# A change to a kernel

A Trainium2 kernel in raw Bass. Each change is traced through the code before it is run; then its result is given, and at the end why.

## The inputs

The reference program's inputs, by name, type and shape:

~~~text
x: float32 [8, 512, 512]
ctx_1024: float32 [8, 512, 512]
L0_attn_Wq: float32 [512, 512]
L0_attn_bq: float32 [512]
L0_attn_Wk: float32 [512, 512]
L0_attn_bk: float32 [512]
L0_attn_Wv: float32 [512, 512]
L0_attn_bv: float32 [512]
L0_attn_dist_emb: float32 [1023, 32]
L0_attn_Wo: float32 [512, 512]
L0_attn_bo: float32 [512]
L0_attn_ln_gamma: float32 [512]
L0_attn_ln_beta: float32 [512]
L0_xattn_Wq: float32 [16, 512, 64]
L0_xattn_bq: float32 [16, 64]
L0_xattn_Wk: float32 [16, 512, 64]
L0_xattn_bk: float32 [16, 64]
L0_xattn_Wv: float32 [16, 512, 64]
L0_xattn_bv: float32 [16, 64]
L0_xattn_Wo: float32 [1024, 512]
L0_xattn_bo: float32 [512]
L0_ffn_slot_query: float32 [1, 16, 512]
L0_ffn_d_Wq: float32 [512, 512]
L0_ffn_d_Wk: float32 [512, 512]
L0_ffn_d_Wv: float32 [512, 512]
L0_ffn_d_Wo: float32 [512, 512]
L0_ffn_d_bq: float32 [512]
L0_ffn_d_bk: float32 [512]
L0_ffn_d_bv: float32 [512]
L0_ffn_d_bo: float32 [512]
L0_ffn_c_Wq: float32 [512, 512]
L0_ffn_c_Wk: float32 [512, 512]
L0_ffn_c_Wv: float32 [512, 512]
L0_ffn_c_Wo: float32 [512, 512]
L0_ffn_c_bq: float32 [512]
L0_ffn_c_bk: float32 [512]
L0_ffn_c_bv: float32 [512]
L0_ffn_c_bo: float32 [512]
L0_ffn_e_ln_g: float32 [16, 512]
L0_ffn_e_ln_b: float32 [16, 512]
L0_ffn_e_W1: float32 [16, 512, 2048]
L0_ffn_e_b1: float32 [16, 2048]
L0_ffn_e_Wg: float32 [16, 512, 2048]
L0_ffn_e_bg: float32 [16, 2048]
L0_ffn_e_W2: float32 [16, 2048, 512]
L0_ffn_e_b2: float32 [16, 512]
~~~

## The kernel

This version passes the check below. Parts that the changes do not touch are left out, as marked.

~~~python
import concourse.bass as bass
from concourse import mybir
from contextlib import ExitStack
F32 = mybir.dt.float32
F32R = mybir.dt.float32r
ALU = mybir.AluOpType
ACT = mybir.ActivationFunctionType
AX = mybir.AxisListType
B, S, E = 8, 512, 512
P = 128
T4 = S // P
K4 = E // P
H = 16
D = E // H
HQ = P // D
# ... lines 16 to 31 left out
WIN = 640
SCALE_A = float(D) ** -0.5
BIG = 3.0e38
def self_attention(nc, dr, sem):
    with ExitStack() as ctx:
        def sb(name, shape, dt=F32):
            return ctx.enter_context(nc.sbuf_tensor(name, shape, dt))
        def ps(name, shape):
            return ctx.enter_context(nc.psum_tensor(name, shape, F32))
        xT = sb("a_xT", [P, K4, S])
        wq, wk, wv = (sb(f"a_w{n}", [P, K4, E]) for n in "qkv")
        cols = sb("a_cols", [P, H // HQ, 3])
# ... lines 44 to 62 left out
        bk = sb("a_bk", [P, XP])
        ps_b = ps("a_ps_b", [P, 3 * 512])
        ps_q, ps_k = ps_b[:, 128:128 + WIN], ps_b[:, 128 + WIN:128 + 2 * WIN]
# ... lines 66 to 68 left out
        ps_c = ps("a_ps_c", [P, 512])
# ... lines 70 to 72 left out
        def inside(g):
            return not isinstance(g, int) or 0 <= g < QUADS
        def steps(e, quad):
            for g in (-2, -1, 0):
                quad(g, g % 4)
            with e.Fori(1, QUADS - 7, 8) as g:
# ... lines 79 to 87 left out
        def _(sp):
            def settle():
                sp.sem_inc(sem["a_sp_waited"], 1)
            def write(g, j, h):
                for kind, st in (("q", stage_q), ("k", stage_k)):
                    sp.wait_ge(sem[f"a_{kind}_staged"], NT * g + T4 * h + T4)
                    settle()
# ... lines 95 to 100 left out
            def read(g, j, h):
                sp.wait_ge(sem[f"a_k_written{h % 2}"], 16 * (2 * g + h // 2 + 1))
                settle()
                free = NT * g + T4 * (h - 3)
                if counts(free):
                    sp.wait_ge(sem["a_summed"], free)
                    settle()
                sp.dma_start(rk[h][:, :, :], sheared("k", j, T4 * h, T4)).then_inc(sem[f"a_rk{h}"], 16)
                for half in range(2):
                    if half == 0:
                        sp.wait_ge(sem[f"a_q_written{h % 2}"], 16 * (2 * g + h // 2 + 1))
                        settle()
                    free = NT * g + T4 * (h - 2) + 2 * half + 2
                    if not (isinstance(g, int) and g == 0 and h < 2):
                        sp.wait_ge(sem["a_summed"], free)
                        settle()
                    n = 2 * (h % 2) + half
                    sp.dma_start(rq[n][:, :, :], sheared("q", j, T4 * h + 2 * half, 2)).then_inc(sem[f"a_rq{n}"], 16)
            def store(g, j):
                sp.wait_ge(sem["a_cx_out"], 2 * g + 2)
                settle()
                sp.dma_start(dr["a_ctxT"](g), v[(j + 3) % 4][:, :]).then_inc(sem["a_stored"], 16)
            def store_kv(g, n):
                sp.wait_ge(sem["a_kv_out"], 4 * g + n + 1)
                settle()
                sp.dma_start(dr[("b_k", "b_v")[n % 2]](2 * g + n // 2), kv[n % 2][:, :])\
                    .then_inc(sem[f"a_kv_stored{n % 2}"], 16)
            def quad(g, j):
                for h in range(HQ):
# ... lines 130 to 137 left out
                    if h == 0 and inside(g - 1):
                        store(g - 1, (j - 1) % 4)
            sp.sem_inc(sem["a_stored"], 16)
            for k in range(K4):
                sp.dma_start(xT[:, k, :], dr["xT"](0)[:, k, :]).then_inc(sem[f"a_x_in{k}"], 16)
                sp.dma_start(wq[:, k, :], dr["a_wq"][:, k, :]).then_inc(sem["a_wq_in"], 16)
            sp.dma_start(cols[:, :, :], dr["a_cols"]).then_inc(sem["a_cols_in"], 16)
# ... lines 145 to 160 left out
        def _(pe):
# ... lines 162 to 174 left out
            def turn(g, i):
                n = NT * g + i
                pe.wait_ge(sem["a_normed"], n + 1)
                if counts(n):
                    pe.wait_ge(sem["a_pt_out"], n)
                for r in range(T4):
                    mm = pe.transpose(ps_t[:, r * P:(r + 1) * P], sc[i % SC][:, r * P:(r + 1) * P], ident[:, :])
                mm.then_inc(sem["a_turned"], 1)
            def bands(g, j, i):
# ... lines 184 to 191 left out
                pe.matmul(ps_q[:, 0:384], qs[j % 2][:, h, rows], eq[:, w:w + 384], start=True, stop=True)
                if counts(free):
                    pe.wait_ge(sem["a_k_staged"], free)
                pe.matmul(ps_q[:, 384:WIN], qs[j % 2][:, h, rows], eq[:, w + 384:w + WIN], start=True, stop=True)
# ... lines 196 to 199 left out
            def project_qk(g, j, which, k):
# ... lines 201 to 211 left out
                mm = pe.matmul(ps_c[:, :], (wq, wk)[which][:, k, j * P:(j + 1) * P], xT[:, k, :],
# ... lines 213 to 215 left out
            def project_v(g, j, t):
                if t == 0:
                    pe.wait_ge(sem["a_lo"], 2 * g + 2)
                for k in range(K4):
                    mm = pe.matmul(ps_c[:, t * P:(t + 1) * P], xT[:, k, t * P:(t + 1) * P], wv[:, k, j * P:(j + 1) * P],
# ... lines 221 to 223 left out
            def context(g, j, half):
                pe.wait_ge(sem["a_pt_out"], NT * g + HALF * (half + 1))
                pe.wait_ge(sem["a_v_out"], g + 1)
                if half == 0 and inside(g + 2):
                    pe.wait_ge(sem["a_lo"], 2 * (g + 2) + 1)
                elif half == 0:
                    pe.wait_ge(sem["a_cx_out"], 2 * g)
                elif inside(g + 2):
                    pe.wait_ge(sem["a_v_out"], g + 3)
                else:
                    pe.wait_ge(sem["a_cx_out"], 2 * g + 1)
                for n in range(2):
                    for late in range(2):
                        for hh in range(2):
                            r, h, row = 2 * late + n, 2 * half + hh, D * (2 * late + hh)
                            mm = pe.matmul(ps_c[row:row + D, :], v[j][:, r * P + D * h:r * P + D * (h + 1)],
                                           pt[:, hh, r, :], start=(n == 0), stop=(n == 1))
                mm.then_inc(sem["a_cx_ready"], 1)
# ... lines 242 to 257 left out
            def quad(g, j):
                for i in range(NT):
# ... lines 260 to 272 left out
                    if i == CX_AT[1] and inside(g - 1):
                        context(g - 1, (j - 1) % 4, 1)
                    if i == CX_AT[0] and inside(g):
                        context(g, j, 0)
# ... lines 277 to 280 left out
                    if i >= LAG_A and inside(g):
                        turn(g, i - LAG_A)
                    elif i < LAG_A and inside(g - 1):
                        turn(g - 1, NT + i - LAG_A)
# ... lines 285 to 291 left out
        def _(act):
            def softexp(g, i):
                n = i % SC
                act.wait_ge(sem["a_summed"], NT * g + i + 1)
                act.activation(sc[n][:, :], sc[n][:, :], ACT.Exp, bias=mx[:, n:n + 1], scale=-1.0,
                               accum_out=sm[:, n:n + 1]).then_inc(sem["a_exped"], 1)
            def stage(g, j, i):
                h, t = i // T4, i % T4
                for kind, src, st in (("q", ps_q, stage_q), ("k", ps_k, stage_k)):
# ... lines 301 to 305 left out
            def high(g, j, which):
# ... lines 307 to 310 left out
                act.activation(hi["qk"[which]][:, :], ps_c[:, :], ACT.Identity, bias=cols[:, j, which:which + 1])\
                   .then_inc(sem["a_hi"], 1)
            def load_x(g):
                act.wait_ge(sem["a_v_ready"], g)
                for k in range(K4):
                    act.dma_start(xT[:, k, :], dr["xT"](g)[:, k, :]).then_inc(sem[f"a_x_in{k}"], 16)
            def kv_out(g, j, n):
# ... lines 318 to 320 left out
                if n % 2 == 0:
                    act.activation(kv[n % 2][:, :], ps_o[:, :], ACT.Identity, bias=bk[:, 2 * j + n // 2:2 * j + n // 2 + 1])\
# ... lines 323 to 330 left out
            def quad(g, j):
                for i in range(NT):
# ... lines 333 to 339 left out
                    if i in HI_AT and inside(g + 2):
                        high(g + 2, (j + 2) % 4, HI_AT.index(i))
                    if i == LOAD_AT and j == 2 and inside(g + 2) and not (isinstance(g, int) and g < 0):
                        load_x(g + 2)
# ... lines 344 to 352 left out
        def _(dve):
            def tables():
# ... lines 355 to 357 left out
                for i, dst in enumerate((eq, ek)):
                    x, rest, part = tab[i], tab[2 + i], rk[i][:, 0:2, :].rearrange("p a b -> p (a b)")
                    mask = emask[:, i:i + 1]
# ... lines 361 to 364 left out
                    dve.tensor_scalar(x, top.bitcast(F32), mask, None, ALU.mult).then_inc(sem["a_tab"], 1)
                    dve.wait_ge(sem["a_tab"], n + 3)
                    dve.tensor_scalar(part, rest, mask, None, ALU.mult).then_inc(sem["a_tab"], 1)
# ... lines 368 to 372 left out
            def low(g, j, which):
# ... lines 374 to 378 left out
                dve.scalar_tensor_tensor(lo[n][:, :], ps_c[:, :], cols[:, j, which:which + 1], hi[n][:, :].bitcast(F32),
                                         ALU.add, ALU.subtract).then_inc(sem["a_lo"], 1)
            def stack(g, j, n):
                h, part = STACKS[n]
                if n == 0:
                    dve.wait_ge(sem["a_lo"], 2 * g + 2)
                free = NT * (g - 2) + T4 * h + T4
                if part == 0 and counts(free):
                    dve.wait_ge(sem["a_score"], free)
                dst, kind, block = ((qs, "q", 1), (qs, "q", 3), (ks, "k", 2), (ks, "k", 3))[part]
                dve.tensor_copy(dst[j % 2][D * block:D * block + D, h, :], lo[kind][D * h:D * h + D, :].bitcast(F32))\
                   .then_inc(sem["a_lo_stacked"], 1)
            def v_out(g, j):
# ... lines 392 to 394 left out
                dve.tensor_copy(v[j][:, :], ps_c[:, :]).then_inc(sem["a_v_out"], 1)
# ... lines 396 to 420 left out
            def cx_out(g, j, half):
                rows, others = slice(64 * half, 64 * half + 64), slice(64 - 64 * half, 128 - 64 * half)
                moved = v[(j + 3) % 4]
                dve.wait_ge(sem["a_cx_ready"], 2 * g + half + 1)
                dve.tensor_copy(moved[rows, :], ps_c[others, :]).then_inc(sem["a_cx_moved"], 1)
                dve.wait_ge(sem["a_cx_moved"], 2 * g + half + 1)
                dve.scalar_tensor_tensor(moved[rows, :], ps_c[rows, :], cols[rows, j, 2:3], moved[rows, :],
                                         ALU.add, ALU.add).then_inc(sem["a_cx_out"], 1)
            def quad(g, j):
                for i in range(NT):
# ... lines 431 to 440 left out
                    if i == CX_OUT_AT[1] and inside(g - 1):
                        cx_out(g - 1, (j - 1) % 4, 1)
                    if i == CX_OUT_AT[0] and inside(g):
                        cx_out(g, j, 0)
                    if i == V_OUT_AT and inside(g + 1):
                        v_out(g + 1, (j + 1) % 4)
                    if i in HI_AT and inside(g + 2):
                        low(g + 2, (j + 2) % 4, HI_AT.index(i))
                    for n in range(NT):
                        late = (STACK_TICKS[n] - i) // NT
                        if STACK_TICKS[n] == i + NT * late and inside(g + 2 - late):
                            stack(g + 2 - late, (j + 2 - late) % 4, n)
# ... lines 453 to 456 left out
        def _(pool):
# ... lines 458 to 463 left out
            def stack(g, j, n, normed):
                h, part = STACKS[n]
                if counts(normed):
                    pool.wait_ge(sem["a_normed"], normed)
                    pool.sem_inc(sem["a_pool_waited"], 1)
                if n == 0:
                    pool.wait_ge(sem["a_hi"], 2 * g + 2)
                    pool.sem_inc(sem["a_pool_waited"], 1)
                free = NT * (g - 2) + T4 * h + T4
                if part == 0 and counts(free):
                    pool.wait_ge(sem["a_score"], free)
                    pool.sem_inc(sem["a_pool_waited"], 1)
                dst, kind, block = ((qs, "q", 0), (qs, "q", 2), (ks, "k", 0), (ks, "k", 1))[part]
                pool.tensor_copy(dst[j % 2][D * block:D * block + D, h, :], hi[kind][D * h:D * h + D, :].bitcast(F32))\
                    .then_inc(sem["a_hi_stacked"], 1)
                pool.wait_ge(sem["a_hi_stacked"], NT * g + n + 1)
                pool.sem_inc(sem["a_pool_waited"], 1)
            def quad(g, j):
                for i in range(NT):
# ... lines 483 to 486 left out
                    for n in range(NT):
                        late = (STACK_TICKS[n] - i) // NT
                        if STACK_TICKS[n] == i + NT * late and inside(g + 2 - late):
                            stack(g + 2 - late, (j + 2 - late) % 4, n, NT * g + i)
            steps(pool, quad)
A_SEMS = ["a_" + n for n in ["dve_waited", "pool_waited", "sp_waited", "wq_in", "wk_in", "wv_in", "cols_in", "tables_in",
                             "ident_in", "hi_stacked", "lo_stacked", "q_staged", "k_staged", "cx_out",
# ... lines 494 to 500 left out
def project_norm(nc, dr, sem, z, chunks, affine):
    with ExitStack() as ctx:
        def sb(name, shape, dt=F32):
            return ctx.enter_context(nc.sbuf_tensor(z + name, shape, dt))
# ... lines 505 to 526 left out
        def steps(e, step):
            for s in range(R):
                step(s, s)
            with e.Fori(R, UNITS - R, R) as s:
# ... lines 531 to 536 left out
        def early(s, n):
            return isinstance(s, int) and s < n
        block = ctx.enter_context(nc.Block())
        @block.sync
        def _(sp):
            def settle():
                sp.sem_inc(sem[z + "sp_waited"], 1)
            def load(u, j):
                if not early(u, R):
                    sp.wait_ge(sem[z + "projected"], u - R + 1)
                    settle()
                    sp.wait_ge(sem[z + "biased"], u - R + 1)
                    settle()
                sp.dma_start(cT[j][:, :, :], dr[z + "cT"](u)).then_inc(sem[f"{z}in{j}"], 16)
                sp.dma_start(x[j][:, :], dr[z + "x"](u)).then_inc(sem[f"{z}in{j}"], 16)
            def store(u, j):
                sp.wait_ge(sem[z + "y"], u + 1)
                settle()
                sp.dma_start(dr[z + "y"](u), y[j][:, :]).then_inc(sem[f"{z}stored{j}"], 16)
                sp.wait_ge(sem[z + "yT"], u + 1)
                settle()
                sp.dma_start(dr[z + "yT"](u), yT[j][:, :, :]).then_inc(sem[f"{z}stored{j}"], 16)
            def step(s, j):
                if has(s, 0):
                    load(s, j)
                if has(s, R - 1):
                    store(s - (R - 1), (j + 1) % R)
# ... lines 564 to 576 left out
        def _(pe):
# ... lines 578 to 584 left out
            def turn(u, j):
                pe.wait_ge(sem[z + "y"], u + 1)
                if not early(u, 2):
                    pe.wait_ge(sem[z + "yT"], u - 1)
                for k in range(K4):
                    mm = pe.transpose(ps_y[j % 2][:, k * P:(k + 1) * P], y[j][:, k * P:(k + 1) * P], ident[:, :])
                mm.then_inc(sem[z + "turned"], 1)
            def step(s, j):
                if has(s, 0):
                    project(s, j)
                if has(s, TURN):
                    turn(s - TURN, (j - TURN) % R)
# ... lines 597 to 667 left out
        def _(act):
            def std(u, j, r):
                act.wait_ge(sem[f"{z}var{r}"], u + 1)
                act.activation(st[j][:, r, 8:9], st[j][:, r, 7:8], ACT.Sqrt, bias=eps[:, r:r + 1])\
                   .then_inc(sem[f"{z}std{r}"], 1)
            def norm(u, j, r):
# ... lines 674 to 677 left out
                act.activation(dst[:, :], h[j][:, :], ACT.Identity, bias=st[j][:, r, 10:11],
# ... lines 679 to 685 left out
                    std(s - SHIFT, (j - SHIFT) % R, 1)
                if has(s, SCALES1):
                    norm(s - SCALES1, (j - SCALES1) % R, 1)
            act.wait_ge(sem[z + "eps"], 2)
            steps(act, step)
def norm_sems(z):
    return [z + n for n in ["sp_waited", "pool_waited", "dve_waited", "const_in", "projected", "biased", "biased_h", "y", "yT",
                            "summed", "turned", "shifted", "scaled", "normed", "eps", "bn0", "bn1",
                            "var0", "var1", "std0", "std1", "inv0", "inv1", "scales0", "scales1"]
            + [f"in{j}" for j in range(8)] + [f"stored{j}" for j in range(8)]]
KD = 64
XH = 16
XW = XH * KD
PAIRS = B * (XH // 2)
NP = 2 * T4
XP = XH // 2
SCALE_B = float(KD) ** -0.5
def cross_attention(nc, dr, sem):
    with ExitStack() as ctx:
        def sb(name, shape, dt=F32):
            return ctx.enter_context(nc.sbuf_tensor(name, shape, dt))
# ... lines 707 to 714 stand in the diff
        sc = [[sb(f"b_sc{j}{i}", [P, S]) for i in range(NP)] for j in range(2)]
        mx, sm, inv = ([sb(f"b_{n}{j}", [P, NP]) for j in range(2)] for n in ("mx", "sm", "inv"))
        pt = sb("b_pt", [P, 2, T4, S])
        cx = [sb(f"b_cx{i}", [P, S]) for i in range(2)]
        mask = sb("b_mask", [P, S])
        ident = sb("b_ident", [P, P])
        ps_s = [ps(f"b_ps_s{i}", [P, 512]) for i in range(4)]
        ps_t = [ps(f"b_ps_t{i}", [P, 512]) for i in range(2)]
        ps_q = ps("b_ps_q", [P, 512])
        ps_c = ps("b_ps_c", [P, 512])
        def width(i):
            return (i // 2 + 1) * P
# ... lines 727 to 737 stand in the diff
            return isinstance(n, int) and n < k
        block = ctx.enter_context(nc.Block())
        @block.sync
# ... lines 741 to 757 stand in the diff
                    settle()
                sp.dma_start(kT[j % 2][:, :], dr["b_k"](n)).then_inc(sem[f"b_k_in{j % 2}"], 16)
            def load_v(n, j):
                if not early(n, 2):
                    sp.wait_ge(sem["b_cx_ready"], n - 1)
                    settle()
                sp.dma_start(v[j % 2][:, :, :].rearrange("p t n -> p (t n)"), dr["b_v"](n))\
                    .then_inc(sem[f"b_v_in{j % 2}"], 16)
            def store(n, j):
                sp.wait_ge(sem["b_cx_out"], n + 1)
# ... lines 768 to 801 stand in the diff
                if i == 0:
                    pe.wait_ge(sem["b_q_out"], n + 1)
                    pe.wait_ge(sem[f"b_k_in{j % 2}"], (n - j % 2) * 8 + 16)
                if not (early(n, 1) and i == 0):
                    pe.wait_ge(sem["b_summed"], NP * n + i)
                for t in (i // 2, i // 2 + 1):
                    for h in range(2):
                        r = slice(KD * h, KD * (h + 1))
                        pe.matmul(ps_s[t % 2 * 2 + h][:, 0:width(2 * t)], qT[j % 2][r, t * P:(t + 1) * P],
                                  kT[j % 2][r, 0:width(2 * t)], start=True, stop=True).then_inc(sem["b_score"], 1)
            def turn(n, j, i):
                pe.wait_ge(sem["b_normed"], NP * n + i + 1)
                if not (early(n, 1) and i < 2):
                    pe.wait_ge(sem["b_pt_out"], NP * n + i - 1)
                for r in range(i // 2 + 1):
                    mm = pe.transpose(ps_t[i % 2][:, r * P:(r + 1) * P], sc[j % 2][i][:, r * P:(r + 1) * P], ident[:, :])
                mm.then_inc(sem["b_turned"], 1)
            def context(n, j):
                pe.wait_ge(sem["b_pt_out"], NP * n + NP)
                pe.wait_ge(sem[f"b_v_in{j % 2}"], (n - j % 2) * 8 + 16)
                if not early(n, 1):
                    pe.wait_ge(sem["b_cx_out"], n)
                for r in range(T4):
                    for h in range(2):
                        mm = pe.matmul(ps_c[KD * h:KD * (h + 1), r * P:S], v[j % 2][:, r, KD * h:KD * (h + 1)],
                                       pt[:, h, r, r * P:S], start=(r == 0), stop=(r == T4 - 1))
                mm.then_inc(sem["b_cx_ready"], 1)
            def pair(n, j):
                for i in range(NP):
                    if i in (0, 4) and inside(n):
                        scores(n, j, i)
                    if not early(n, 1):
                        turn(n - 1, (j - 1) % 4, i)
# ... lines 835 to 844 stand in the diff
            def q_out(n, j):
# ... lines 846 to 852 stand in the diff
                               bias=mx[j % 2][:, i:i + 1], scale=-1.0,
                               accum_out=sm[j % 2][:, i:i + 1]).then_inc(sem["b_exped"], 1)
            def cx_out(n, j):
# ... lines 856 to 874 stand in the diff
                c = S - width(i)
                dve.wait_ge(sem["b_score"], NP * n + i + 1)
                if not early(n, 2):
                    dve.wait_ge(sem["b_turned"], NP * (n - 2) + i + 1)
                dve.sem_inc(sem["b_dve_waited"], 1)
                dve.tensor_tensor_reduce(out=sc[j % 2][i][:, 0:width(i)], in0=ps_s[i % 4][:, 0:width(i)],
                                         in1=mask[:, c:S], scale=-SCALE_B, scalar=BIG, op0=ALU.add, op1=ALU.min,
                                         accum_out=mx[j % 2][:, i:i + 1]).then_inc(sem["b_summed"], 1)
            def invert(n, j, i):
                dve.wait_ge(sem["b_exped"], NP * n + i + 1)
                dve.reciprocal(inv[j % 2][:, i:i + 1], sm[j % 2][:, i:i + 1]).then_inc(sem["b_inverse"], 1)
            def pt_out(n, i):
                h, t = i % 2, i // 2
                dve.wait_ge(sem["b_turned"], NP * n + i + 1)
                if i == 0 and not early(n, 1):
                    dve.wait_ge(sem["b_cx_ready"], n)
                dve.tensor_copy(pt[:, h, 0:t + 1, t * P:(t + 1) * P],
                                ps_t[i % 2][:, 0:width(i)].rearrange("p (r n) -> p r n", n=P))\
                   .then_inc(sem["b_pt_out"], 1)
            def pair(n, j):
                for half in (0, 4):
                    if inside(n):
                        for i in range(half, half + 4):
                            add_max(n, j, i)
                    for i in range(half, half + 4):
                        if not early(n, 1):
                            pt_out(n - 1, i)
# ... lines 902 to 908 stand in the diff
            def norm(n, j, i):
                pool.wait_ge(sem["b_inverse"], NP * n + i + 1)
                pool.sem_inc(sem["b_pool_waited"], 1)
                pool.tensor_scalar(sc[j % 2][i][:, 0:width(i)], sc[j % 2][i][:, 0:width(i)], inv[j % 2][:, i:i + 1],
                                   None, ALU.mult).then_inc(sem["b_normed"], 1)
            with pool.Fori(0, PAIRS, 2) as n:
                for j in range(2):
# ... lines 916 to 922 stand in the diff
HS = H * NS
SB = NS * B
SCALE_F = float(D) ** -0.5
def loop(e, n, step, lag):
    for s in range(2):
        step(s, s)
    with e.Fori(2, n - 2, 2) as s:
        for j in range(2):
            step(s + j, j)
    for s in range(n - 2, n + lag):
        step(s, s % 2)
def inside(s, lag, n):
    return not isinstance(s, int) or 0 <= s - lag < n
def early(s, n):
    return isinstance(s, int) and s < n
def norm_and_slots(nc, dr, sem, first):
    with ExitStack() as ctx:
        def sb(name, shape, dt=F32):
            return ctx.enter_context(nc.sbuf_tensor("f_" + name, shape, dt))
        def ps(name, shape):
            return ctx.enter_context(nc.psum_tensor("f_" + name, shape, F32))
# ... lines 944 to 952 left out
        bias = sb("bias", [P, E])
# ... lines 954 to 962 left out
        cols = sb("cols", [P, 3, K4])
# ... lines 964 to 968 left out
        wq, wkT = (mixed[:, 2 * i:2 * i + 2, :, :].rearrange("p b k n -> p (b k n)").rearrange("p (k n) -> p k n", k=K4)
                   for i in range(2))
        o, h = x[0], x[1]
        cx = x[2][:, :].rearrange("p (k n) -> p k n", k=K4)
# ... lines 973 to 981 left out
        def _(sp):
            def settle():
                sp.sem_inc(sem["f_sp_waited"], 1)
            def load(u):
                if u >= CT:
                    sp.wait_ge(sem["f_projected"], u - CT + 1)
                    settle()
                if u >= R:
                    sp.wait_ge(sem["f_y"], u - R + 1)
                    settle()
                sp.dma_start(cT[u % CT][:, :, :], dr["nb_cT"](u)).then_inc(sem[f"f_in{u % R}"], 16)
                sp.dma_start(x[u % R][:, :], dr["nb_x"](u)).then_inc(sem[f"f_in{u % R}"], 16)
            def store(b):
                sp.wait_ge(sem["f_y"], T4 * b + T4)
                settle()
                sp.dma_start(dr["x2_out"](b), y[b % 2][:, :, :]).then_inc(sem[f"f_stored{b % 2}"], 16)
                sp.wait_ge(sem["f_yT"], T4 * b + T4)
                settle()
                sp.dma_start(dr["x2T_out"](b), yT[b % 2][:, :, :]).then_inc(sem[f"f_stored{b % 2}"], 16)
# ... lines 1001 to 1003 left out
            sp.dma_start(bias[:, :], dr["nb_bo"]).then_inc(sem["f_bias_in"], 16)
# ... lines 1005 to 1007 left out
            for tile, n in ((wq, "d_wq"), (sqT[:, :, :], "sqT"), (cols[:, :, :], "d_cols"), (wkT, "d_wkT")):
                sp.dma_start(tile, dr[n]).then_inc(sem["f_setup_in"], 16)
            for u in range(CT, UNITS):
# ... lines 1011 to 1019 left out
                if u == UNITS // 2 + 6:
                    sp.dma_start(first["bias"][:, :, :, :], dr["e_bias"]).then_inc(sem["d_const_in"], 16)
                if u % T4 == 2 and u >= 2 * T4:
                    store((u - 2 * T4) // T4)
            for b in range(B - 2, B):
                store(b)
            sp.wait_ge(sem["f_o"], 2)
            settle()
# ... lines 1028 to 1032 left out
        def _(pe):
# ... lines 1034 to 1040 left out
            def turn(u):
                pe.wait_ge(sem["f_y"], u + 1)
                if u:
                    pe.wait_ge(sem["f_yT"], u)
                for k in range(K4):
                    mm = pe.transpose(ps_y[:, k * P:(k + 1) * P], y[u // T4 % 2][:, u % T4, k * P:(k + 1) * P], ident[:, :])
                mm.then_inc(sem["f_turned"], 1)
            def queries():
                pe.wait_ge(sem["f_setup_in"], 64)
                for m in range(K4):
                    for k in range(K4):
                        mm = pe.matmul(ps_m[:, 0, m * NS:(m + 1) * NS], wq[:, k, m * P:(m + 1) * P], sqT[:, k, :],
                                       start=(k == 0), stop=(k == K4 - 1))
                mm.then_inc(sem["f_q_ready"], 1)
            def folded():
                pe.wait_ge(sem["f_qd"], 1 + K4 * HQ)
                for m in range(K4):
                    mm = pe.matmul(ps_m[64 * (m % 2):64 * (m % 2) + 64, 1, m // 2:m // 2 + 1],
                                   qd[:, m, :, :].rearrange("p h s -> p (h s)"), cols[:, 1, m:m + 1],
# ... lines 1060 to 1097 left out
            for s in range(STEPS):
# ... lines 1099 to 1106 left out
                if 0 <= s - 2 < UNITS:
                    turn(s - 2)
# ... lines 1109 to 1125 left out
            for m in range(K4):
                mm = pe.matmul(ps_s[:, 1, :], cx[:, m, :], wo[:, m, :], start=(m == 0), stop=(m == K4 - 1))
# ... lines 1128 to 1133 left out
        def _(pool):
            pool.wait_ge(sem["f_bias_in"], 16)
            for u in range(UNITS):
                pool.wait_ge(sem[f"f_in{u % R}"], 32 * (u // R) + 32)
                pool.sem_inc(sem["f_pool_waited"], 1)
                pool.tensor_tensor(x[u % R][:, :], x[u % R][:, :], bias[:, :], ALU.add).then_inc(sem["f_biased"], 1)
        @block.vector
        def _(dve):
# ... lines 1142 to 1171 left out
            def spread():
# ... lines 1173 to 1175 left out
                for m in range(K4):
                    for hh in range(HQ):
                        r = slice(D * hh, D * (hh + 1))
                        dve.tensor_scalar(qd[r, m, hh, :], ps_m[r, 0, m * NS:(m + 1) * NS], cols[r, 0, m:m + 1], None,
# ... lines 1180 to 1230 left out
            for m in range(K4):
                ins = dve.tensor_scalar(cx[:, m, :], ps_s[:, 0, m * SB:(m + 1) * SB], cols[:, 2, m:m + 1], None, ALU.add)
# ... lines 1233 to 1249 left out
        def _(act):
            def std(u):
                act.wait_ge(sem["f_var"], u + 1)
                act.activation(st[u % R][:, 8:9], st[u % R][:, 7:8], ACT.Sqrt, bias=eps[:, :]).then_inc(sem["f_std"], 1)
            def norm(u):
# ... lines 1255 to 1259 left out
                act.activation(y[b % 2][:, t, :], x[u % R][:, :], ACT.Identity, bias=st[u % R][:, 10:11],
                               scale=st[u % R][:, 9:10]).then_inc(sem["f_y"], 1)
            def softexp(b):
                j = b % 2
                for i in range(2):
                    act.wait_ge(sem["f_max"], 2 * b + i + 1)
                    act.activation(sc[j][:, i, :], sc[j][:, i, :], ACT.Exp, bias=sm[j][:, i, 0:1], scale=-1.0,
# ... lines 1267 to 1285 left out
            act.activation(ns[:, 8:9], ns[:, 7:8], ACT.Sqrt, bias=eps[:, :]).then_inc(sem["f_o_std"], 1)
F_SEMS = ["f_" + n for n in ["sp_waited", "pool_waited", "dve_waited", "const_in", "bias_in", "setup_in", "end_in",
                             "projected", "biased", "summed", "bn", "var", "std", "inv", "scales", "y", "turned", "yT",
                             "q_ready", "qd", "cb_ready", "cb", "a_ready", "a", "scored", "scaled", "max", "exped",
                             "sum_inv", "probs", "probs_turned", "pt", "mixed", "mixed_out", "cx_ready", "cx", "o_ready",
# ... lines 1291 to 1295 left out
def experts(nc, dr, sem, first):
    with ExitStack() as ctx:
        def sb(name, shape, dt=F32):
            return ctx.enter_context(nc.sbuf_tensor("d_" + name, shape, dt))
# ... lines 1300 to 1304 left out
        hT, bias, ident = first["hT"], first["bias"], first["ident"]
# ... lines 1306 to 1316 left out
        def _(sp):
            def settle():
                sp.sem_inc(sem["d_sp_waited"], 1)
            def step(e, j):
                if not early(e, 2):
                    sp.wait_ge(sem["d_wide"], 2 * e - 3)
                    settle()
                if not early(e, 1):
                    sp.dma_start(w1[j][:, :, :], dr["w1"](e)).then_inc(sem[f"d_w1_in{j}"], 16)
                if not early(e, 2):
                    sp.wait_ge(sem["d_wide"], 2 * e - 2)
                    settle()
                if not early(e, 1):
                    sp.dma_start(wg[j][:, :, :], dr["wg"](e)).then_inc(sem[f"d_wg_in{j}"], 16)
                if not early(e, 2):
                    sp.wait_ge(sem["d_narrow"], e - 1)
                    settle()
# ... lines 1334 to 1365 left out
        def _(dve):
            def step(e, j):
# ... lines 1368 to 1374 left out
                for i in range(2):
                    dve.wait_ge(sem["d_turned"], 2 * e + i + 1)
                    dve.tensor_tensor(act_in[:, i, :, :],
                                      ps_t[:, i, :].rearrange("p (n r) -> p n r", r=32)[:, :, 0:B],
                                      bias[:, e, i, :].unsqueeze(2).to_broadcast([P, FC, B]), ALU.add)\
# ... lines 1380 to 1423 left out
def slots_to_tokens(nc, dr, sem):
    with ExitStack() as ctx:
        def sb(name, shape, dt=F32):
            return ctx.enter_context(nc.sbuf_tensor("e_" + name, shape, dt))
# ... lines 1428 to 1430 left out
        cols = sb("cols", [P, 3, K4])
# ... lines 1432 to 1440 left out
        xT = [sb(f"xT{i}", [P, K4, S]) for i in range(2)]
# ... lines 1442 to 1454 left out
        def _(sp):
            def settle():
                sp.sem_inc(sem["e_sp_waited"], 1)
            def load(b, j):
                if not early(b, 2):
                    sp.wait_ge(sem["e_scored"], b - 1)
                    settle()
                    sp.wait_ge(sem["e_xb"], b - 1)
                    settle()
                sp.dma_start(xT[j][:, :, :], dr["x2T"](b)).then_inc(sem[f"e_in{j}"], 16)
                sp.dma_start(x[j][:, :, :], dr["x2"](b)).then_inc(sem[f"e_in{j}"], 16)
            def store(b, j):
                sp.wait_ge(sem["e_normed"], b + 1)
                settle()
                sp.dma_start(dr["out"](b), h[j][:, :, :]).then_inc(sem[f"e_stored{j}"], 16)
            def step(s, j):
                if inside(s, -1, B):
                    load(s + 1, 1 - j)
                if inside(s, 1, B):
                    store(s - 1, 1 - j)
            for j in range(2):
                sp.sem_inc(sem[f"e_stored{j}"], 16)
            for tile, n in ((o[:, :], "o1"), (y[:, :], "y_all"), (b2[:, :], "e_b2"), (ident[:, :], "ident"),
                            (wk[:, :, :], "c_wk"), (wv[:, :, :], "c_wv"), (cols[:, :, :], "c_cols"),
# ... lines 1479 to 1487 left out
        def _(pe):
# ... lines 1489 to 1522 left out
            def scores(b, j):
# ... lines 1524 to 1526 left out
                for t in range(T4):
                    for k in range(K4):
                        mm = pe.matmul(ps_s[:, t // 2, (t % 2) * HS:(t % 2 + 1) * HS], xT[j][:, k, t * P:(t + 1) * P],
# ... lines 1530 to 1532 left out
            def turn(b, j):
                pe.wait_ge(sem["e_probs"], b + 1)
                if not early(b, 1):
                    pe.wait_ge(sem["e_pt"], b)
                for i in range(2):
                    for t in range(T4):
                        mm = pe.transpose(ps_t[:, i, t * P:(t + 1) * P], sc[j][:, t, i * P:(i + 1) * P], ident[:, :])
                mm.then_inc(sem["e_turned"], 1)
# ... lines 1541 to 1549 left out
            def step(s, j):
                if inside(s, 0, B):
                    scores(s, j)
                if inside(s, 1, B):
                    turn(s - 1, 1 - j)
# ... lines 1555 to 1572 left out
        def _(dve):
# ... lines 1574 to 1580 left out
            for m in range(K4):
                dve.tensor_copy(bq[:, m, :], cols[:, 0, m:m + 1].to_broadcast([P, P])).then_inc(sem["e_bq"], 1)
# ... lines 1583 to 1585 left out
            for i, dst in enumerate((kd, vd)):
                dve.wait_ge(sem["e_kv_ready"], i + 1)
                for m in range(K4):
                    for hh in range(HQ):
                        r = slice(D * hh, D * (hh + 1))
                        dve.tensor_scalar(dst[r, m, :, hh, :],
                                          ps_s[r, i, m * SB:(m + 1) * SB].rearrange("p (s b) -> p b s", b=B),
                                          cols[r, 1 + i, m:m + 1], None, ALU.add).then_inc(sem["e_kd"], 1)
# ... lines 1594 to 1665 left out
        def _(act):
            fold_out(act, 1, lambda d, s: act.activation(d, s, ACT.Copy))
            def step(s, j):
# ... lines 1669 to 1677 left out
                if inside(s, 1, B):
                    act.wait_ge(sem["e_var"], b + 1)
                    act.activation(st[i][:, :, 8:9], st[i][:, :, 7:8], ACT.Sqrt, bias=eps[:, :])\
                       .then_inc(sem["e_std"], 1)
                    act.wait_ge(sem["e_scales"], b + 1)
                    for t in range(T4):
                        ins = act.activation(h[i][:, t, :], h[i][:, t, :], ACT.Identity, bias=st[i][:, t, 10:11],
# ... lines 1685 to 1710 left out
        "c_bo": bc("c_bo"), "out": lambda b: out[b].rearrange("(t p) e -> p t e", p=P),
    }
def attention_views(nc, t, x1T):
    chunks = lambda ap: ap.rearrange("(k p) n -> p k n", p=P)
    group = lambda n, per: (lambda q: chunks(t[n][q % per]))
    batch = lambda ap, per: (lambda q: chunks(ap[q // per]))
    scratch = lambda name, shape: nc.dram_tensor(name, shape, F32).ap()
    col = lambda ap: (lambda u: ap[u // T4].rearrange("(k p) (t n) -> t p k n", p=P, n=P)[u % T4])
    tok = lambda ap: (lambda u: ap.rearrange("b (t p) e -> (b t) p e", p=P)[u])
    bc = lambda ap: ap.partition_broadcast(P)
    ctx1, ctx2 = scratch("ctx1", (QUADS, P, S)), scratch("ctx2", (PAIRS, P, S))
    kv2 = [scratch(n, (PAIRS, P, S)) for n in ("k2", "v2")]
    x1, x2, x2T = (scratch(n, (B, S, E)) for n in ("x1", "x2", "x2T"))
    whole = lambda ap: ap.rearrange("(b m) p s -> b (m p) s", b=B)
    dr = {
        "ident": t["ident"], "emask": t["emask"], "dist_rev": t["dist_rev"], "dist_fwd": t["dist_fwd"],
        "xT": batch(t["xT"], QUADS // B), "a_cols": t["a_cols"],
        "a_band_q": scratch("band_q", (2, HQ, P, T4, WIN)),
        "a_band_k": scratch("band_k", (2, HQ, P, T4, WIN)), "a_ctxT": lambda q: ctx1[q],
        "a_oc": batch(t["ctxT"], QUADS // B), "b_wkv": lambda i: t["b_wkv"][i], "b_bk": t["b_bk"],
        "b_k": lambda q: kv2[0][q], "b_v": lambda q: kv2[1][q],
# ... lines 1732 to 1738 stand in the diff
        "x2T_out": lambda b: x2T[b].rearrange("(k p) s -> p k s", p=P),
    }
    for n in "qkv":
        dr["a_w" + n] = chunks(t["a_w" + n])
    dr["b_wq"] = lambda q: t["b_wq"][q % (PAIRS // B)]
    return dr, x2, x2T
def program(nc, t, out):
    shared = {}
    def run(phase, names, *more, last=()):
        sems = {n: nc.alloc_semaphore(n) for n in names}
        phase(nc, dr, {**sems, **shared}, *more)
        sems.update({n: shared.pop(n) for n in last})
        nc.clear_and_free_semaphores(list(sems.values()))
        nc.all_engine_barrier()
    x1T = nc.dram_tensor("x1T", (B, E, S), F32).ap()
    dr, x2, x2T = attention_views(nc, t, x1T)
    dr.update(ffn_views(nc, t, x2, x2T, out))
    run(self_attention, A_SEMS)
    run(project_norm, norm_sems("na_"), "na_", K4, True)
    run(cross_attention, B_SEMS)
    with ExitStack() as ctx:
        def sb(name, shape):
            return ctx.enter_context(nc.sbuf_tensor("d_" + name, shape, F32))
        first = {"w1": sb("w10", [P, K4, F]), "wg": sb("wg0", [P, K4, F]), "hT": sb("hT", [P, K4, SB + 24]),
                 "bias": sb("bias", [P, NS, 2, FC]), "ident": sb("ident", [P, P])}
        shared.update({n: nc.alloc_semaphore(n) for n in FIRST_SEMS})
        run(norm_and_slots, F_SEMS, first)
        run(experts, D_SEMS, first, last=FIRST_SEMS)
    run(slots_to_tokens, E_SEMS)
def kernel(**inputs):
    import numpy as np
    import concourse.bacc as _bacc
    from concourse.bass_utils import run_bass_kernel_spmd as _run
    nc = _bacc.Bacc("TRN2", target_bir_lowering=False, num_devices=1, dynamic_dma_scratch_size=2048)
    a = {}
    c = np.ascontiguousarray
    i = {k: np.asarray(v) for k, v in inputs.items()}
    a["x"] = i["x"]
    a["xT"] = c(i["x"].transpose(0, 2, 1))
    a["ctxT"] = c(i["ctx_1024"].transpose(0, 2, 1))
    for n in "qkv":
        a[f"a_w{n}"] = i[f"L0_attn_W{n}"]
    a["a_cols"] = c(np.stack([i[f"L0_attn_b{n}"].reshape(-1, P) for n in "qkv"]).transpose(2, 1, 0))
    w = {n: i[f"L0_xattn_W{n}"].reshape(-1, 2, K4, P, KD).transpose(0, 3, 2, 1, 4).reshape(-1, P, K4 * P) for n in "qkv"}
# ... lines 1783 to 1789 stand in the diff
    for n, rows in (("dist_fwd", table), ("dist_rev", table[::-1])):
        d = np.zeros((1024, D), np.float32)
        d[:1023] = rows
        a[n] = c(np.tile(d.T, (4, 1)))
    block = np.arange(P) // D
    a["emask"] = c(np.stack([block < 2, block % 2 == 0], axis=1).astype(np.float32))
    a["ident"] = np.eye(P, dtype=np.float32)
    mask = np.zeros((P, S), np.float32)
    mask[:, S - P:] = np.where(np.tril(np.ones((P, P), bool)), 0.0, -1e30)
    a["mask"] = mask
    for n in ("d_Wq", "d_Wv", "d_Wo", "c_Wk", "c_Wv", "c_Wo"):
        a[n] = i["L0_ffn_" + n]
    for n in ("d_Wk", "c_Wq"):
        a[n + "T"] = c(i["L0_ffn_" + n].T)
    for z in "dc":
        a[z + "_cols"] = c(np.stack([i[f"L0_ffn_{z}_b{n}"].reshape(4, P) for n in "qkv"]).transpose(2, 0, 1))
        a[z + "_bo"] = i[f"L0_ffn_{z}_bo"]
    a["slots"] = c(i["L0_ffn_slot_query"][0])
    a["sqT"] = c(i["L0_ffn_slot_query"][0].T)
    for n in ("e_ln_g", "e_ln_b", "e_b2", "e_W1", "e_Wg", "e_W2"):
        a[n] = i["L0_ffn_" + n]
    a["e_bias"] = c(np.stack([i["L0_ffn_e_b1"], i["L0_ffn_e_bg"]], axis=1)
                    .reshape(NS, 2, FQ, 4, P).transpose(4, 0, 1, 3, 2).reshape(P, NS, 2, FC))
# ... lines 1813 to 1817 left out
~~~

## The check

Each version is built for the chip and then run in the instruction-level simulator with its race detector on. The run must end, and the outputs must be finite and agree with the reference within bounds. A version can fail by a data race, a semaphore race, a deadlock, NaN or inf, wrong values, a read of memory that it has not written, or a refusal by the build. The simulator fills memory that was never written with NaN and refuses most reads of bytes that still belong to an earlier tile.

## Change 1, to the kernel above

~~~diff
--- before.py
+++ after.py
@@ -707,8 +707,8 @@
         def ps(name, shape):
             return ctx.enter_context(nc.psum_tensor(name, shape, F32))
         xT = [sb(f"b_xT{i}", [P, K4, S]) for i in range(2)]
-        wq = [sb(f"b_wq{i}", [P, K4, P]) for i in range(2)]
-        cols = [sb(f"b_cols{i}", [P, 2]) for i in range(4)]
+        wq = sb("b_wq", [P, XP, K4, P])
+        cols = sb("b_cols", [P, XP, 2])
         qT = [sb(f"b_qT{i}", [P, S]) for i in range(2)]
         kT = [sb(f"b_kT{i}", [P, S]) for i in range(2)]
         v = [sb(f"b_v{i}", [P, T4, P]) for i in range(2)]
@@ -727,11 +727,11 @@
         def steps(e, pair):
             for n in range(4):
                 pair(n, n)
-            with e.Fori(4, PAIRS - 12, 8) as n:
-                for j in range(8):
-                    pair(n + j, j % 4)
-            for n in range(PAIRS - 12, PAIRS + 1):
-                pair(n, n % 4)
+            with e.Fori(4, PAIRS - 28, 16) as n:
+                for j in range(16):
+                    pair(n + j, (4 + j) % 16)
+            for n in range(PAIRS - 28, PAIRS + 1):
+                pair(n, n % 16)
         def inside(n):
             return not isinstance(n, int) or 0 <= n < PAIRS
         def early(n, k):
@@ -741,17 +741,11 @@
         def _(sp):
             def settle():
                 sp.sem_inc(sem["b_sp_waited"], 1)
-            def load_q(n, j):
-                if not early(n, 2):
-                    sp.wait_ge(sem["b_q_ready"], n - 1)
+            def load_x(n, j):
+                if not early(n, 16):
+                    sp.wait_ge(sem["b_q_ready"], n - 8)
                     settle()
-                s = sem[f"b_in{j % 2}"]
-                sp.dma_start(wq[j % 2][:, :, :].rearrange("p k n -> p (k n)"), dr["b_wq"](n)).then_inc(s, 16)
-                sp.dma_start(xT[j % 2][:, :, :], dr["x1T"](n)).then_inc(s, 16)
-                if not early(n, 4):
-                    sp.wait_ge(sem["b_cx_out"], n - 3)
-                    settle()
-                sp.dma_start(cols[j][:, :], dr["b_cols"](n)).then_inc(s, 16)
+                sp.dma_start(xT[j // XP][:, :, :], dr["x1T"](n)).then_inc(sem[f"b_in{j // XP}"], 16)
             def load_k(n, j):
                 if not early(n, 2):
                     sp.wait_ge(sem["b_score"], NP * (n - 1))
@@ -768,34 +762,37 @@
                 settle()
                 sp.dma_start(dr["b_cxT"](n), cx[j % 2][:, :]).then_inc(sem[f"b_stored{j % 2}"], 16)
             def pair(n, j):
+                if j % XP == 0 and inside(n + XP):
+                    load_x(n + XP, (j + XP) % 16)
+                if not early(n, 2):
+                    store(n - 2, (j - 2) % 16)
                 if inside(n + 2):
-                    load_q(n + 2, (j + 2) % 4)
-                if not early(n, 2):
-                    store(n - 2, (j - 2) % 4)
-                if inside(n + 2):
-                    load_k(n + 2, (j + 2) % 4)
+                    load_k(n + 2, (j + 2) % 16)
                 if inside(n + 1) and not early(n, 1):
-                    load_v(n + 1, (j + 1) % 4)
-            load_q(0, 0)
+                    load_v(n + 1, (j + 1) % 16)
+            load_x(0, 0)
+            sp.dma_start(wq[:, 0, :, :].rearrange("p k n -> p (k n)"), dr["b_wq"](0)).then_inc(sem["b_wq_in0"], 16)
+            sp.dma_start(cols[:, :, :], dr["b_cols"]).then_inc(sem["b_const_in"], 16)
             load_k(0, 0)
             sp.dma_start(ident[:, :], dr["ident"]).then_inc(sem["b_const_in"], 16)
             sp.dma_start(mask[:, :], dr["mask"]).then_inc(sem["b_const_in"], 16)
-            load_q(1, 1)
             load_k(1, 1)
+            for m in range(1, XP):
+                sp.dma_start(wq[:, m, :, :].rearrange("p k n -> p (k n)"), dr["b_wq"](m)).then_inc(sem["b_wq_in"], 16)
             load_v(0, 0)
             load_v(1, 1)
             steps(sp, pair)
-            store(PAIRS - 1, (PAIRS - 1) % 4)
+            store(PAIRS - 1, (PAIRS - 1) % 16)
             for i in range(2):
                 sp.wait_ge(sem[f"b_stored{i}"], 16 * (PAIRS // 2))
         @block.tensor
         def _(pe):
             def project_q(n, j, k):
                 if k == 0:
-                    pe.wait_ge(sem[f"b_in{j % 2}"], (n - j % 2) * 24 + 48)
+                    pe.wait_ge(sem[f"b_in{j // XP}"], n - j + 16)
                     if not early(n, 1):
                         pe.wait_ge(sem["b_q_out"], n)
-                mm = pe.matmul(ps_q[:, :], wq[j % 2][:, k, :], xT[j % 2][:, k, :], start=(k == 0), stop=(k == K4 - 1))
+                mm = pe.matmul(ps_q[:, :], wq[:, j % XP, k, :], xT[j // XP][:, k, :], start=(k == 0), stop=(k == K4 - 1))
                 if k == K4 - 1:
                     mm.then_inc(sem["b_q_ready"], 1)
             def scores(n, j, i):
@@ -835,10 +832,12 @@
                     if i in Q_OF_PAIR and inside(n + 1):
                         project_q(n + 1, (j + 1) % 4, Q_OF_PAIR.index(i))
                 if not early(n, 1):
-                    context(n - 1, (j - 1) % 4)
+                    context(n - 1, (j - 1) % 16)
+            pe.wait_ge(sem["b_wq_in0"], 16)
             for k in range(K4):
                 project_q(0, 0, k)
-            pe.wait_ge(sem["b_const_in"], 32)
+            pe.wait_ge(sem["b_wq_in"], 16 * (XP - 1))
+            pe.wait_ge(sem["b_const_in"], 48)
             steps(pe, pair)
         @block.scalar
         def _(act):
@@ -846,7 +845,7 @@
                 act.wait_ge(sem["b_q_ready"], n + 1)
                 if not early(n, 2):
                     act.wait_ge(sem["b_score"], NP * (n - 1))
-                act.activation(qT[j % 2][:, :], ps_q[:, :], ACT.Identity, bias=cols[j][:, 0:1]).then_inc(sem["b_q_out"], 1)
+                act.activation(qT[j % 2][:, :], ps_q[:, :], ACT.Identity, bias=cols[:, j % XP, 0:1]).then_inc(sem["b_q_out"], 1)
             def softexp(n, j, i):
                 act.wait_ge(sem["b_summed"], NP * n + i + 1)
                 act.activation(sc[j % 2][i][:, 0:width(i)], sc[j % 2][i][:, 0:width(i)], ACT.Exp,
@@ -856,19 +855,19 @@
                 act.wait_ge(sem["b_cx_ready"], n + 1)
                 if not early(n, 2):
                     act.wait_ge(sem[f"b_stored{j % 2}"], (n - j % 2) * 8)
-                act.activation(cx[j % 2][:, :], ps_c[:, :], ACT.Identity, bias=cols[j][:, 1:2]).then_inc(sem["b_cx_out"], 1)
+                act.activation(cx[j % 2][:, :], ps_c[:, :], ACT.Identity, bias=cols[:, j % XP, 1:2]).then_inc(sem["b_cx_out"], 1)
             def pair(n, j):
                 for i in range(NP):
                     if inside(n):
                         softexp(n, j, i)
                     if i == 3 and not early(n, 2):
-                        cx_out(n - 2, (j - 2) % 4)
+                        cx_out(n - 2, (j - 2) % 16)
                 if inside(n + 1):
-                    q_out(n + 1, (j + 1) % 4)
-            act.wait_ge(sem["b_in0"], 48)
+                    q_out(n + 1, (j + 1) % 16)
+            act.wait_ge(sem["b_const_in"], 48)
             q_out(0, 0)
             steps(act, pair)
-            cx_out(PAIRS - 1, (PAIRS - 1) % 4)
+            cx_out(PAIRS - 1, (PAIRS - 1) % 16)
         @block.vector
         def _(dve):
             def add_max(n, j, i):
@@ -902,7 +901,7 @@
                         if inside(n) and i % 2:
                             invert(n, j, i - 1)
                             invert(n, j, i)
-            dve.wait_ge(sem["b_const_in"], 32)
+            dve.wait_ge(sem["b_const_in"], 48)
             steps(dve, pair)
         @block.gpsimd
         def _(pool):
@@ -916,7 +915,7 @@
                     for i in range(NP):
                         norm(n + j, j, i)
 Q_OF_PAIR = [1, 2, 5, 7]
-B_SEMS = (["b_dve_waited", "b_pool_waited", "b_sp_waited", "b_const_in", "b_in0", "b_in1", "b_k_in0", "b_k_in1", "b_v_in0", "b_v_in1",
+B_SEMS = (["b_dve_waited", "b_pool_waited", "b_sp_waited", "b_const_in", "b_in0", "b_wq_in0", "b_wq_in", "b_in1", "b_k_in0", "b_k_in1", "b_v_in0", "b_v_in1",
            "b_q_ready", "b_q_out", "b_cx_out", "b_stored0", "b_stored1", "b_score", "b_summed", "b_exped",
            "b_inverse", "b_normed", "b_turned", "b_pt_out", "b_cx_ready"])
 NS = 16
@@ -1732,7 +1731,7 @@
         "na_wo": chunks(t["attn_Wo"]), "na_bo": bc(t["attn_bo"]), "gamma": bc(t["attn_ln_gamma"]),
         "beta": bc(t["attn_ln_beta"]), "na_cT": col(whole(ctx1)), "na_x": tok(t["x"]), "na_y": tok(x1),
         "na_yT": col(x1T),
-        "mask": t["mask"], "x1T": batch(x1T, PAIRS // B), "b_cols": lambda q: t["b_cols"][q % (PAIRS // B)],
+        "mask": t["mask"], "x1T": batch(x1T, PAIRS // B), "b_cols": t["b_cols"],
         "b_cxT": lambda q: ctx2[q],
         "nb_wo": chunks(t["xattn_Wo"]), "nb_bo": bc(t["xattn_bo"]), "nb_cT": col(whole(ctx2)), "nb_x": tok(x1),
         "x2_out": lambda b: x2[b].rearrange("(t p) e -> p t e", p=P),
@@ -1783,7 +1782,7 @@
     a["b_wq"] = c(w["q"])
     a["b_wkv"] = c(np.concatenate([w["k"], w["v"]], axis=2))
     a["b_bk"] = c(i["L0_xattn_bk"].reshape(-1, P).T)
-    a["b_cols"] = c(np.stack([i[f"L0_xattn_b{n}"].reshape(-1, P) for n in "qv"], axis=2))
+    a["b_cols"] = c(np.stack([i[f"L0_xattn_b{n}"].reshape(-1, P) for n in "qv"], axis=2).transpose(1, 0, 2))
     for n in ("attn_Wo", "attn_bo", "attn_ln_gamma", "attn_ln_beta", "xattn_Wo", "xattn_bo"):
         a[n] = i["L0_" + n]
     table = i["L0_attn_dist_emb"]
~~~

### Trace

1. The diff in order.
- Tensors: `wq` goes from two `[P, K4, P]` buffers to one `[P, XP, K4, P]`. `cols` goes from four `[P, 2]` to one `[P, XP, 2]`.
- `steps`: four head pairs, then a Fori over 4..PAIRS-28 with step 16 and j `(4 + j) % 16`, then a tail from PAIRS-28 with `n % 16`.
- SP: `load_q` becomes `load_x`, one xT load per 8 pairs, on `b_in{j // XP}`. Eight wq slices load once, on `b_wq_in0` and `b_wq_in`. `cols` loads once on `b_const_in`. Index moduli go from 4 to 16.
- PE: `project_q` waits for `n - j + 16` on `b_in{j // XP}` and reads `wq[:, j % XP, k, :]` and `xT[j // XP]`. `context` takes `% 16`. The start waits change.
- ACT: biases come from `cols[:, j % XP, ...]`, moduli become 16, the start wait is `b_const_in` 48. DVE: start wait 48.
- Semaphore list: two new names. Views and host: `b_cols` is one array, transposed to (1, 0, 2).

2. Constants. B = 8 and XH = 16, so PAIRS = 64, XP = 8, NP = 8. The Fori runs from 4 to 36 in steps of 16: n = 4 and n = 20. It covers pairs 4..35. The tail covers 36..64, the last being the drain pair. In the loop the index is (4 + j) % 16 with n = 4 or 20, so it equals pair % 16. The tail starts at 36 % 16 = 4 and continues correctly. The trip ranges are sound.

3. Space. wq grows from 4 KiB to 16 KiB per partition. The printed tensors are xT 16 KiB, wq 16, qT/kT/v 12, sc 32, pt 16, cx 4, mask 2, ident 0.5, plus small ones: roughly 99 KiB. This is far below 208 KiB.

4. Cols layout. `np.stack(..., axis=2)` of two (8, 128) arrays gives (8, 128, 2). The transpose gives (128, 8, 2), which matches `[P, XP, 2]`. The SP load `dr["b_cols"]` is now an array and no longer a call; no printed caller still calls it. The reads `cols[:, j % XP, 0:1]` are [P, 1] biases in SBUF for ScalarE, which is legal. For pair n, j = n % 16 gives head pair n % 8, as the old `q % (PAIRS // B)` did.

5. Constant semaphores. `b_const_in` receives 16 each from cols, ident and mask, 48 in all. PE, ACT and DVE wait for 48, the full total, so each waits for all three DMAs whatever order they land in. The Trainium skill's DMA page says that only the full count means landed. `b_wq_in` gets seven DMAs, 112 in total, and PE waits for `16 * (XP - 1)` = 112. `b_wq_in0` gets one, and the wait is 16. Both names stand in B_SEMS.

6. xT slot reuse on SP. `load_x(n)` for n = 16 overwrites xT[0], last used by pairs 0..7. It waits for `b_q_ready` at n - 8 = 8, which is eight finished projections. For n = 8 slot 1 is fresh, so no wait is needed. At pair 0, j = 0, `load_x(8, 8)` increments b_in1. At pair 8, j = 8, `load_x(16, 0)` increments b_in0 next. So b_in0 stays at 16 from the start until SP reaches pair 8 and `b_q_ready` reaches 8.

7. Does PE pass the index in the same modulus? `pair` on PE keeps the context line `project_q(n + 1, (j + 1) % 4, Q_OF_PAIR.index(i))`. It is not among the changed lines, while `context(n - 1, (j - 1) % 16)` beside it is. `turn(n - 1, (j - 1) % 4, i)` also keeps 4, but uses only `j % 2`, so it is harmless. `project_q` uses j in full: `j // XP`, `j % XP` and `n - j + 16`. With (j + 1) % 4 the value lies in 0..3, so `j // XP` is always 0.

8. First projections by hand.
- `project_q(0, 0, k)`: b_in0 >= 0 - 0 + 16 = 16, met by `load_x(0, 0)`.
- Pair 0: `project_q(1, 1, .)`: 1 - 1 + 16 = 16, met; wq slice 1, xT[0]. Right.
- Pair 1: `project_q(2, 2, .)`: 16, met. Pair 2: `project_q(3, 3, .)`: 16, met.
- Pair 3, j = 3: `project_q(4, (3 + 1) % 4 = 0, 0)`: b_in0 >= 4 - 0 + 16 = 20. b_in0 holds 16.

9. Can anything raise b_in0 to 20? Only `load_x` with j // XP = 0 does, and its next call is `load_x(16, 0)` at SP pair 8. That call waits for `b_q_ready` >= 8. At this moment PE has finished projections 0..3, so b_q_ready is 4, and the fifth is the one blocked. The two waits need each other.

10. SP does not even get that far. PE in pair 3 issues `scores(3, 3, 0)` at i = 0 before blocking at i = 1. `b_score` then stands at 24 + 4 = 28. SP at its pair 3 runs `load_k(5, 5)`, which waits for `b_score` >= NP * 4 = 32. The second half of pair 3's scores comes at i = 4, behind the blocked wait on the in-order PE stream. SP stops there. ACT stops at `q_out(4, ...)` waiting for `b_q_ready` >= 5. DVE and Pool run out of scores. All engines wait.

11. Is there an earlier failure on the way? Pairs 0..3 read wq slices 0..3 after `b_wq_in0` and `b_wq_in`, and xT[0] after its load. Parities in `kT[j % 2]`, `v[j % 2]` and `cx[j % 2]` are kept, since j and n share parity under either modulus. `b_stored` at `(n - j % 2) * 8` is unchanged. `load_k(4, 4)` at SP pair 2 waits for 24, which the three earlier pairs reach. Nothing in the printed lines fails before the wait for 20. Were it ever passed, pair 4 would use wq slice 0 instead of 4, giving wrong values, but the run does not get there.

12. Weighing. The wait for 20 on b_in0 is fixed by static integers in the head pairs and can never be met, on every schedule. The wrong weight slice is second and hidden behind it. The forecast is a hang in cross attention, at PE's projection of pair 4.

Verdict before the run: it deadlocks (chance of passing: 2 in 100).

### Result

The version deadlocked.

~~~text
DeadlockException: Deadlock detected!
simulate(): machine quiescent with 17 timeline(s) still parked — deadlock:
  Core 0: SP waits for PE, PE waits for SP.
  The program has branches, so an instruction said to be still to come may never run.
  Core 0: SP is stuck at I-19470 (EventSemaphore, just before kernel.py:753): b_score (Sem117) is 28 and must be >= 32. PE I-20233 (Matmult, kernel.py:807) would add 1, but comes 9 instructions after I-20221, where PE is stuck; 355 more instructions would add to it.
  Core 0: P
~~~

## Trying a fix

Steps 7 to 10 found this fault. SP's message, `b_score` at 28 against 32, is `load_k(5, 5)` in step 10; I-20233 is queued behind PE's stop at I-20221, whose own report is cut off. The repair is to call `project_q` with modulus 16.

~~~diff
--- before.py
+++ after.py
@@ -831,5 +831,5 @@
                         turn(n - 1, (j - 1) % 4, i)
                     if i in Q_OF_PAIR and inside(n + 1):
-                        project_q(n + 1, (j + 1) % 4, Q_OF_PAIR.index(i))
+                        project_q(n + 1, (j + 1) % 16, Q_OF_PAIR.index(i))
                 if not early(n, 1):
                     context(n - 1, (j - 1) % 16)
~~~

Pair 4 now passes index 4, waits for 16 and reads weight slice 4. Pair 8 waits for 16 on `b_in1`, and pair 16 for 32 on `b_in0`, whose second load needs only eight finished projections. `turn` keeps modulus 4 but uses parity alone. Space and semaphores stay as they were. The remaining risk is a fault in the later pairs, which the first run never reached; the counts recounted there agree. Chance of passing: 93 in 100.

The patched version passed the check.

The run confirms the repair and the forecast's counts for the later pairs; the patched version was not run on a chip. The patch cures the fault: it corrects only the index, gives up no part of the change and adds no wait. No other place needs mending: the modulus 4 left in `turn(n - 1, (j - 1) % 4, i)` feeds only `sc[j % 2]`, and 4 is even.

## Why change 1 failed

The rule comes from the code: a wait needs an increment that can be reached. Before the change `project_q` used only `j % 2`, in `wq[j % 2]`, `xT[j % 2]`, `b_in{j % 2}` and `(n - j % 2) * 24 + 48`, so any even modulus served at its call. A chip would hang too (not run); the Trainium skill's page on debugging hangs lists unsatisfiable semaphore waits as a cause.

The trace in hindsight. The forecast was right. Steps 7 to 9 decided it.

Step 10 is false twice. "ACT stops at `q_out(4, ...)`": `softexp(3, 3, 4)` comes first and needs b_summed 29, while it is 28. "DVE and Pool run out of scores": DVE stops earlier, at `pt_out(2, 2)`, which needs b_turned 19 against 18. Pool then waits for b_inverse 27 against 26. Neither slip touches the SP and PE cycle.

The second fault, wq slice 0 used for pair 4, came from the same index and is absent from the patched version, where `j % XP` is 4.

To carry over. When a function starts to use an index in full where it used only its parity, as `project_q` does with `j // XP`, `j % XP` and `n - j + 16`, check the modulus at every call on every engine. Try the first trip at which the old modulus wraps.
